# A change to a kernel

A Trainium2 kernel in raw Bass. Each change is traced through the code before it is run; then its result is given, and at the end why.

## The inputs

From the reference program:

~~~python
kernel_name = 'mk_flamingo_gated_d2_seqx_r8_46d15c'
~~~

The reference program's inputs, by name, type and shape:

~~~text
x: float32 [2, 256, 128]
ctx_1024: float32 [2, 512, 128]
mask_1x1xSxS2_bk0: bool [1, 1, 256, 512]
mask_BxSxS2_bk1: bool [2, 256, 512]
g_xattn: float32 [2]
g_ffn: float32 [2]
L0_xattn_Wq: float32 [128, 128]
L0_xattn_bq: float32 [128]
L0_xattn_Wk: float32 [128, 128]
L0_xattn_bk: float32 [128]
L0_xattn_Wv: float32 [128, 128]
L0_xattn_bv: float32 [128]
L0_xattn_Wo: float32 [128, 128]
L0_xattn_bo: float32 [128]
L0_ffn_weight: float32 [128, 128]
L1_xattn_W_Q: float32 [1024, 128]
L1_xattn_b_Q: float32 [1024]
L1_xattn_W_K: float32 [1024, 128]
L1_xattn_b_K: float32 [1024]
L1_xattn_W_V: float32 [1024, 128]
L1_xattn_b_V: float32 [1024]
L1_xattn_W_out: float32 [128, 1024]
L1_xattn_b_out: float32 [128]
L1_ffn_Wg: float32 [128, 32]
L1_ffn_W1: float32 [32, 128, 64]
L1_ffn_W2: float32 [32, 64, 128]
L1_ffn_W3: float32 [32, 128, 64]
L1_ffn_Ws1: float32 [128, 128]
L1_ffn_Ws2: float32 [128, 128]
L1_ffn_Ws3: float32 [128, 128]
~~~

## The kernel

This version passes the check below. Parts that the changes do not touch are left out, as marked.

~~~python
import concourse.bass as bass
from concourse import mybir
from contextlib import ExitStack
F32 = mybir.dt.float32
F32R = mybir.dt.float32r
BF16 = mybir.dt.bfloat16
U8 = mybir.dt.uint8
ALU = mybir.AluOpType
ACT = mybir.ActivationFunctionType
X = mybir.AxisListType.X
P = 128
B, SQ, SK = 2, 256, 512
TOK = B * SQ
NT = TOK // P
NC = B * SK // P
NQ = SQ // P
NK = SK // P
LN_EPS = 1e-5
COL, NCOLS = {}, 0
# ... lines 20 to 23 left out
EXPERTS, HID, TOP = 32, 64, 4
CAP = 4 * TOK * TOP // EXPERTS
PAIRS = EXPERTS // 2
HALVES = PAIRS + 1
# ... lines 28 to 31 left out
NKQ = 3
class Block:
    def __init__(self, m, layer, b, g, first):
        self.m, self.layer, self.b, self.g, self.first = m, layer, b, g, first
        self.heads, self.width, self.depth = ((4, 32, 8), (2, 64, 64))[layer]
        self.groups = (4, 8)[layer]
# ... lines 38 to 41 left out
        self.copy_at = self.mix_at + (2 if layer == 1 and not last else 1)
        self.out_at = self.copy_at + 1
def make_blocks():
    blocks, first = [], 0
    for layer in range(2):
        for b in range(B):
            for g in range((4, 8)[layer]):
                blocks.append(Block(len(blocks), layer, b, g, first))
                first = blocks[-1].end
# ... lines 51 to 59 stand in the diff
    for k in BLOCKS[8:]:
        plan.setdefault(k.first - 13, []).append(("k", k.m))
        plan.setdefault(k.first - 11, []).append(("q", k.m))
    for n, name in enumerate(("kn", "qn", "v0")):
        plan.setdefault(LN01_AT + 7 + n, []).append((name, 1))
    for two in range(8):
        for half in range(2):
            plan.setdefault(BLOCKS[8 + 2 * two].first - 4 + 4 * half, []).append(("v1", two, half))
    plan.setdefault(18, []).append(("turn_fw",))
    plan.setdefault(LN01_AT + 5, []).append(("ln", 0, 1))
    for b in range(B):
        for o, job in ((3, ("ln", 1, b)), (5, ("rotate", b)), (9, ("turn_xq", b)), (11, ("ffn", b)),
                       (15, ("ln", 2, b))):
            plan.setdefault(Y_DONE[0, b] + o, []).append(job)
    after = {}
# ... lines 75 to 81 stand in the diff
    place, count = {}, [0, 0]
    for j in order:
        i = 1 if j in last else number[j] % 2
        place[j] = (i, count[i])
        count[i] += 1
    highs, count = {}, 0
    for j in order:
        if j[0] in ("k", "q", "kn", "qn"):
            count += 1
            highs[j] = count
    return before, plan, after, number, place, highs
BEFORE, PLAN, AFTER, NUMBER, PLACE, HIGHS = make_plan()
# ... lines 94 to 99 stand in the diff
                    [("ctx", 0), ("ctx", 1)] + [("w1", g) for g in range(8)] + [("ctx", 2), ("ctx", 3)]))
EXPERT_PIECES = (slice(0, 6), slice(6, 12), slice(12, HALVES))
PIECES_FROM = 14
VALUES_AT = {4: (0, (0, 1, 2, 3)), 20: (1, (0,)), 22: (1, (1,)), 29: (1, (2,)), 37: (1, (3,))}
def mixes(k):
    return k.b + 1 if k.layer == 0 else k.m - 5
# ... lines 106 to 112 left out
def build(nc, a, out):
    ctx = ExitStack()
    with ctx:
        def sb(name, shape, dt=F32):
            return ctx.enter_context(nc.sbuf_tensor(name, shape, dt))
        def sem(name):
            return ctx.enter_context(nc.semaphore(name))
        bank = [ctx.enter_context(nc.psum_tensor(f"bank{i}", [P, 512], F32)) for i in range(8)]
        score_bank = bank[0:2]
# ... lines 122 to 128 stand in the diff
        lo_k, lo_q = cols[:, COL["lo_k"]], cols[:, COL["lo_q"]]
        lo_gate, gates = cols[:, COL["lo_gate"]], cols[:, COL["gates"]]
        bq00, bk00 = cols[:, COL["bq00"]], cols[:, COL["bk00"]]
        bq0, bk0, bv0, bq1, bk1, bv1 = (cols[:, COL[n]] for n in ("bq0", "bk0", "bv0", "bq1", "bk1", "bv1"))
        neg_half = cols[:, COL["neg_half"]]
        tanh_g = sb("tanh_g", [P, 4])
        warm = sb("warm", [P, 1])
        x_sb = sb("x_sb", [P, NT, P])
        xn = sb("xn", [P, NT, P])
        xnT = sb("xnT", [P, 2, TOK])
        x1_high = sb("x1_high", [P, TOK], F32R)
        x1_low = sb("x1_low", [P, TOK], F32R)
# ... lines 141 to 144 left out
        tmp = sb("tmp", [P, NQ, P])
# ... lines 146 to 160 left out
        we3 = shared[:, 0:HALVES * P].rearrange("p (e c) -> p e c", e=HALVES)
        parts = sb("parts", [P, 6144], F32R)
# ... lines 163 to 165 left out
        gateT = parts[:, 4096:4608]
        minus_bq0 = sb("minus_bq0", [P, 1])
        minus_bk0 = sb("minus_bk0", [P, 1])
        bo0 = sb("bo0", [P, P])
        w1_flat = sb("w1_flat", [P, 8 * 3 * P])
        w1_full = w1_flat[:, :].rearrange("p (g i c) -> p g i c", g=8, i=3)
        we1 = w1_flat[:, 0:HALVES * P].rearrange("p (e c) -> p e c", e=HALVES)
        w1_early = sb("w1_early", [P, 4, 2, 3, P], F32R)
# ... lines 174 to 176 left out
        bo1 = sb("bo1", [P, P])
        mask1 = sb("mask1", [P, B, NQ, SK], BF16)
        k1_high = sb("k1_high", [P, NKQ, SK], F32R)
        k1_low = sb("k1_low", [P, 2, SK], F32R)
        q1_split = sb("q1_split", [P, 2, 2, SQ], F32R)
        k1_both = sb("k1_both", [P, NKQ, 2, SK], F32R)
        high_k, high_q = k1_high[:, 2, :], x1_high[:, 0:SQ]
        q1 = sb("q1", [P, NKQ, 2, 2, SQ], F32R)
        q1_high, q1_both = q1[:, :, :, 0, :], q1[:, :, :, 1, :]
        small = sb("small", [P, 5 * P])
        fw, fq, fwT = (small[:, P * i:P * i + P] for i in range(3))
# ... lines 188 to 193 left out
        wg = sb("wg", [P, EXPERTS])
        we2 = sb("we2", [P, HALVES, P])
# ... lines 196 to 201 left out
        room = sb("room", [P, NQ])
        sel_b = sb("sel_b", [P, NT, EXPERTS], BF16)
        ex, sc, above, equal, run, sel, kept = (small[:, 64 * i:64 * i + 64].rearrange("p (t e) -> p t e", t=NQ) for i in range(7))
        wgt = small[:, 4 * P - 64:5 * P - 64].rearrange("p (t i e) -> p t i e", t=NQ, i=2)
# ... lines 206 to 212 stand in the diff
            return (w1_early if g < 4 else w1_late)[:, g % 4, n, :, :]
# ... lines 214 to 222 stand in the diff
        tanh_ready = sem("tanh_ready")
        fw_ready = sem("fw_ready")
        dve_step = sem("dve_step")
        var_ready = sem("var_ready")
# ... lines 227 to 229 left out
        scored = sem("scored")
        maxed = sem("maxed")
# ... lines 232 to 235 left out
        copied = [sem("copied0"), sem("copied1")]
        mixed = sem("mixed")
        mix_copied = sem("mix_copied")
        projected_out = sem("projected_out")
        job_done = sem("job_done")
        job_free = [sem("job_free0"), sem("job_free1")]
        half_done = sem("half_done")
# ... lines 243 to 250 left out
        x1_high_ready = sem("x1_high_ready")
# ... lines 252 to 254 left out
        y_used = sem("y_used")
# ... lines 256 to 258 left out
        spread_ready = sem("spread_ready")
        wgt_ready = sem("wgt_ready")
        gate_copied = sem("gate_copied")
        gateT_ready = sem("gateT_ready")
        u_ready = sem("u_ready")
        v_ready = sem("v_ready")
        g_ready = sem("g_ready")
# ... lines 266 to 271 stand in the diff
        def ln_tiles(n, b):
# ... lines 273 to 278 stand in the diff
        staged_q = nc.dram_tensor("staged_q", (B, P, 4, SQ), F32R, kind="Internal").ap()
        block = ctx.enter_context(nc.Block())
        @block.sync
        def _(sp):
            sp.dma_start(x_sb[:, 0:NQ, :], a["x"][:, 0:NQ, :]).then_inc(ld["x0"], 16)
            sp.dma_start(ctxT[:, 0:SK], a["ctxT"][:, 0:SK]).then_inc(ld["ctx0"], 16)
            sp.dma_start(m0_u8[:, :, :], a["mask0"]).then_inc(ld["m0"], 16)
            sp.dma_start(w0T[:, :, :], a["w0T"]).then_inc(ld["w0"], 16)
            sp.dma_start(x_sb[:, NQ:NT, :], a["x"][:, NQ:NT, :]).then_inc(ld["x1"], 16)
            sp.dma_start(ctxT[:, SK:2 * SK], a["ctxT"][:, SK:2 * SK]).then_inc(ld["ctx1"], 16)
            sp.dma_start(bo0[:, :], a["L0_xattn_bo"].partition_broadcast(P)).then_inc(ld["bo0"], 16)
            sp.dma_start(fw[:, :], a["L0_ffn_weight"]).then_inc(ld["fw"], 16)
            sp.dma_start(had[:, :], a["hadamard"]).then_inc(ld["had"], 16)
            def stage_k0(b):
                sp.wait_ge(*freed(("kn", b)))
# ... lines 294 to 335 left out
            def stack_k(k):
                i, s = k.m % 2, k.m % NKQ
                sp.wait_ge(*freed(("k", k.m)))
                sp.wait_ge(scored, BLOCKS[k.m - NKQ].end)
                for h in range(2):
                    sp.dma_start(k1_both[own[h], s, h, :].bitcast(F32), k1_low[own[h], i, :].bitcast(F32)).then_inc(k_stacked[s], 16)
                    sp.dma_start(k1_both[own[1 - h], s, h, :].bitcast(F32), k1_high[own[h], s, :].bitcast(F32)).then_inc(k_stacked[s], 16)
            def stack_q(k):
                i, s = k.m % 2, k.m % NKQ
                sp.wait_ge(*freed(("q", k.m)))
                sp.wait_ge(scored, BLOCKS[k.m - NKQ].end)
                for h in range(2):
                    sp.dma_start(q1[own[h], s, h, :, :].bitcast(F32),
                                 q1_split[own[h], i, 0, :].bitcast(F32).unsqueeze(1).to_broadcast([64, 2, SQ])).then_inc(q_stacked[s], 16)
                    sp.dma_start(q1_both[own[1 - h], s, h, :].bitcast(F32),
                                 q1_split[own[h], i, 1, :].bitcast(F32)).then_inc(q_stacked[s], 16)
            for t in sorted(PLAN):
                for j in PLAN[t]:
                    if j[0] in ("k", "q") and BLOCKS[j[1]].layer == 1:
# ... lines 355 to 366 stand in the diff
                             x_sb[:, NQ * b:NQ * b + NQ, :]).then_inc(stored, 16)
            sp.wait_ge(stored, 16 * B)
        @block.gpsimd
        def _(pool):
            late = [0]
            def publish_late(ins):
                late[0] += 1
                ins.then_inc(late_ready, 1)
                pool.wait_ge(late_ready, late[0])
            def rstd_of(n, b):
                pool.wait_ge(var_ready, LN[n, b] + 1)
                ts = ln_tiles(n, b)
                cols = slice(ts[0], ts[-1] + 1)
                pool.tensor_tensor(rstd[:, cols], veps[:, cols], neg_half[:, cols], ALU.pow).then_inc(rstd_ready, 1)
            def norm(u):
                pool.wait_ge(recipped, u + 1)
                p = probs[:, u % NP, :]
                pool.tensor_scalar(p, p, rsum[:, u % NCOL:u % NCOL + 1], 1.0, ALU.mult, ALU.mult).then_inc(normed, 1)
            splits = [0]
            def split(high, low, full, ready):
                splits[0] += 1
                pool.tensor_scalar(high, full, 1.0, 1.0, ALU.mult, ALU.mult).then_inc(split_step, 1)
                pool.wait_ge(split_step, splits[0])
                pool.tensor_tensor(low, full, high.bitcast(F32), ALU.subtract).then_inc(ready, 1)
            def split_part(what, n):
                if what == "ctx":
                    if n % 2 == 0:
                        pool.wait_ge(ld[f"ctx{n // 2}"], 16)
                    c = slice(n * SQ, (n + 1) * SQ)
                    split(ctx_high[:, c], ctx_low[:, c], ctxT[:, c], ctx_split)
                else:
                    pool.wait_ge(ld["w1"], 16)
# ... lines 399 to 404 stand in the diff
            rstd_of(0, 0)
            pool.wait_ge(ld["m0"], 16)
            pool.tensor_scalar(mask0[:, :, :], m0_u8[:, :, :], FAR, -FAR, ALU.mult, ALU.add).then_inc(mask_ready[0], 1)
            publish_late(pool.memset(q0[:, 1:4, :, :].bitcast(F32), 0.0))
# ... lines 409 to 411 left out
            def values(b, g):
                if b:
                    pool.wait_ge(mixed, g + 1)
                pool.wait_ge(*freed(("v0", b)))
                cols_of = [x[:, :, :].rearrange("p k (h j c) -> p k h j c", h=4, j=4)[:, :, :, g, :] for x in (val[:, g, :, :], v_flat)]
                pool.tensor_scalar(cols_of[0], cols_of[1], 1.0, 1.0, ALU.mult, ALU.mult).then_inc(val_ready, 1)
            for t in range(-LEAD, TOTAL):
                if 0 <= t + LEAD - 3 < TOTAL:
                    norm(t + LEAD - 3)
                if t in VALUES_AT:
                    b, groups = VALUES_AT[t]
                    for g in groups:
# ... lines 424 to 429 stand in the diff
                    if t == Y_DONE[0, b] + 1:
                        rstd_of(1, b)
                    if t == Y_DONE[0, b] + 13:
                        rstd_of(2, b)
                if t == Y_DONE[1, 0] + 2:
                    rstd_of(3, 0)
                if t >= 12 and t % 2 == 0 and t < 12 + 2 * B * NQ:
                    pool.wait_ge(ld["m1"], 16)
                    b, i = divmod((t - 12) // 2, NQ)
                    pool.tensor_scalar(mask1[:, b, i, :], m1_u8[:, b, i, :], -FAR, 0.0, ALU.mult,
                                       ALU.add).then_inc(mask_ready[1], 1)
                if t == TOTAL // 2 + 8:
                    pool.wait_ge(normed, t + LEAD - 2)
                    publish_late(pool.memset(ones32[:, :], 1.0))
                    publish_late(pool.memset(ones_b[:, :], 1.0))
                    publish_late(pool.affine_select(out=before_b[:, :], in_=ones_b[:, :], compare_op=ALU.is_gt,
# ... lines 446 to 452 stand in the diff
            act.dma_start(cols[:, :], a["cols"]).then_inc(ld["cols"], 16)
            act.dma_start(ident[:, :], a["ident"]).then_inc(ld["ident"], 16)
            def exp(u):
                act.wait_ge(maxed, u + 1)
# ... lines 457 to 463 left out
            def copy_turned(u):
                k, h, qt = unit(u)
                act.wait_ge(turned, u + 1)
                if k.m >= 2:
                    act.wait_ge(mixed, k.m - 1)
                act.activation(probsT[:, k.m % 2, h, :, qt * P:qt * P + P],
                               turn_bank[u % 2][:, :].rearrange("p (k q) -> p k q", q=P),
                               ACT.Copy).then_inc(copied[u % 2], 1)
# ... lines 472 to 478 left out
            def job(j):
# ... lines 480 to 484 left out
                if name in ("k", "q"):
                    k = BLOCKS[j[1]]
                    cols = SK if name == "k" else SQ
                    i, row = k.m % 2, slice(k.g, k.g + 1)
                    if k.layer == 0:
                        high, sign, bias = ((high_q, lo_q, minus_bq0), (high_k, lo_k, minus_bk0))[name == "k"]
                        act.wait_ge(minus_ready, 2)
                        act.activation(high, job_bank[:, 0:cols], ACT.Identity, bias=bias[:, 0:1],
                                       scale=sign[:, 0:1]).then_inc(high_ready, 1)
                        return
                    bias = (bq1, bk1)[name == "k"]
                    if name == "k":
                        act.wait_ge(scored, BLOCKS[k.m - NKQ].end)
                        high = k1_high[:, k.m % NKQ, :]
                    else:
# ... lines 500 to 503 left out
                        high = q1_split[:, i, 0, :]
                    act.activation(high, job_bank[:, 0:cols], ACT.Identity, bias=bias[:, row]).then_inc(high_ready, 1)
                elif name == "kn":
                    act.activation(k1_high[:, j[1], :], job_bank[:, :], ACT.Identity, bias=bk0[:, 0:1]).then_inc(high_ready, 1)
                elif name == "qn":
                    act.activation(q1_split[:, j[1], 0, :], job_bank[:, 0:SQ], ACT.Identity, bias=bq0[:, 0:1]).then_inc(high_ready, 1)
                elif name == "ln":
                    ts = ln_tiles(*j[1:])
# ... lines 512 to 517 stand in the diff
                    act.activation(xh[:, :, :].rearrange("p t c -> p (t c)"), job_bank[:, 0:SQ], ACT.Copy).then_inc(free, 1)
                elif name == "turn_fw":
                    act.activation(fwT[:, :], job_bank[:, 0:P], ACT.Copy).then_inc(free, 1)
                elif name == "turn_xq":
                    act.activation(xqT[:, :], job_bank[:, 0:SQ], ACT.Copy).then_inc(free, 1)
                elif name == "logits":
                    act.wait_ge(lmax_ready, j[1] + 1)
                    for t in range(NQ):
                        ins = act.activation(ex[:, t, :], job_bank[:, t * EXPERTS:(t + 1) * EXPERTS], ACT.Exp,
                                             bias=lg[:, t:t + 1], accum_out=ls[:, t:t + 1])
                        ins.then_inc(*((free, 1) if t == NQ - 1 else (half_done, 1)))
                elif name == "turn_gate":
                    act.activation(gate_full[:, :], job_bank[0:2 * EXPERTS, 0:SQ], ACT.Copy).then_inc(gate_copied, 1)
                    act.activation(gate_hi[:, :], job_bank[0:2 * EXPERTS, 0:SQ], ACT.Copy).then_inc(free, 1)
            act.wait_ge(warm_ready, 1)
            act.activation(warm[:, :], warm[:, :], ACT.Exp)
            act.wait_ge(ld["cols"], 16)
            for j in BEFORE:
                job(j)
            act.activation(tanh_g[:, :], gates[:, :], ACT.Tanh).then_inc(tanh_ready, 1)
            def attend(t):
                for k in BLOCKS:
                    if t == k.copy_at and (k.layer or k.g == 3):
                        mix_copy(k)
                for j in PLAN.get(t - 1, ()):
                    job(j)
                if 0 <= t + LEAD - 2 < TOTAL:
                    exp(t + LEAD - 2)
                if 0 <= t - 1 < TOTAL and on_act(t - 1):
# ... lines 547 to 572 stand in the diff
            def step(ins):
                steps[0] += 1
                ins.then_inc(dve_step, 1)
                dve.wait_ge(dve_step, steps[0])
            def steps_of(instructions):
                for ins in instructions:
                    steps[0] += 1
                    ins.then_inc(dve_step, 1)
                dve.wait_ge(dve_step, steps[0])
            def ln_stats(n, b):
# ... lines 583 to 585 left out
                cols = slice(ts[0], ts[-1] + 1)
                dve.tensor_scalar(veps[:, cols], mv[:, cols, 1], LN_EPS, None, ALU.add).then_inc(var_ready, 1)
            def ln_norm(n, b):
                dve.wait_ge(rstd_ready, LN[n, b] + 1)
                for t in ln_tiles(n, b):
                    dve.tensor_scalar(xn[:, t, :], x_sb[:, t, :], mv[:, t, 0:1], rstd[:, t:t + 1],
# ... lines 592 to 598 stand in the diff
                dve.scalar_tensor_tensor(out=x, in0=y, scalar=tanh_g[:, gate:gate + 1], in1=x,
                                         op0=ALU.mult, op1=ALU.add).then_inc(y_used, 1)
                dve.wait_ge(y_used, 2 * layer + b + 1)
            def mask_max(u):
                k, h, qt = unit(u)
                dve.wait_ge(scored, u + 1)
# ... lines 605 to 608 left out
                dve.tensor_tensor_reduce(out=masked[:, u % NS, :], in0=score_bank[u % 2][:, :], in1=mask,
                                         scale=-float(k.depth) ** -0.5, scalar=3.0e38, op0=ALU.add, op1=ALU.min,
                                         accum_out=neg_max[:, c:c + 1]).then_inc(maxed, 1)
# ... lines 612 to 617 left out
            def copy_turned(u):
                k, h, qt = unit(u)
                dve.wait_ge(turned, u + 1)
                if k.m >= 2:
                    dve.wait_ge(mixed, k.m - 1)
                dve.tensor_copy(probsT[:, k.m % 2, h, :, qt * P:qt * P + P],
                                turn_bank[u % 2][:, :].rearrange("p (k q) -> p k q", q=P)).then_inc(copied[u % 2], 1)
            def job(j):
                name, n = j[0], NUMBER[j]
                job_bank, free = job_banks[PLACE[j][0]], job_free[PLACE[j][0]]
                if name == "v0":
                    dve.wait_ge(job_done, n + 1)
# ... lines 630 to 632 left out
                elif name in ("kn", "qn"):
                    dve.wait_ge(high_ready, HIGHS[j])
                    if name == "kn":
                        low, bank_in, bias, high = k1_low[:, j[1], :], job_bank[:, :], bk0, k1_high[:, j[1], :]
                    else:
                        low, bank_in, bias, high = q1_split[:, j[1], 1, :], job_bank[:, 0:SQ], bq0, q1_split[:, j[1], 0, :]
                    dve.scalar_tensor_tensor(out=low, in0=bank_in, scalar=bias[:, 0:1], in1=high.bitcast(F32),
                                             op0=ALU.add, op1=ALU.subtract).then_inc(free, 1)
                elif name == "v1":
                    two, half = j[1:]
                    dve.wait_ge(job_done, n + 1)
                    if two >= 1:
# ... lines 645 to 652 stand in the diff
                    k = BLOCKS[j[1]]
                    i, row = k.m % 2, slice(k.g, k.g + 1)
                    if k.layer == 0:
                        dve.wait_ge(high_ready, HIGHS[j])
                        if name == "k":
                            dve.scalar_tensor_tensor(out=k0[:, 0, :], in0=job_bank[:, :], scalar=bk00[:, 0:1], in1=high_k.bitcast(F32),
                                                     op0=ALU.add, op1=ALU.add).then_inc(free, 1)
                            return
                        for h in range(4):
                            r = slice(32 * h, 32 * h + 32)
                            ins = dve.scalar_tensor_tensor(out=q0[r, 0, h, :], in0=job_bank[r, 0:SQ], scalar=bq00[r, 0:1],
                                                           in1=high_q[r, :].bitcast(F32), op0=ALU.add, op1=ALU.add)
                            ins.then_inc(q0_ready if h < 3 else free, 1)
                        return
                    dve.wait_ge(high_ready, HIGHS[j])
                    if name == "k":
# ... lines 669 to 672 left out
                        low, bank_in, bias, high = k1_low[:, i, :], job_bank[:, :], bk1, k1_high[:, k.m % NKQ, :]
                    else:
# ... lines 675 to 678 left out
                        low, bank_in, bias, high = q1_split[:, i, 1, :], job_bank[:, 0:SQ], bq1, q1_split[:, i, 0, :]
# ... lines 680 to 795 left out
            for t in range(-LEAD, EXPERTS_AT):
# ... lines 797 to 804 left out
                if 0 <= t - 1 < TOTAL and not on_act(t - 1):
                    copy_turned(t - 1)
                if t in (11, 12, 13):
                    ternary(t - 11)
                if t == LN01_AT:
                    dve.wait_ge(ld["x1"], 16)
                    ln_stats(0, 1)
                if t == LN01_AT + 2:
                    ln_norm(0, 1)
# ... lines 814 to 838 stand in the diff
                for t, src in enumerate(tiles):
                    ins = pe.transpose(dst[0:rows, t * P:t * P + P], src, ident[:, :])
                return ins
            def three(dst, high, low, moving_high, moving_low):
                pe.matmul(dst, high, moving_high, start=True, stop=False)
                pe.matmul(dst, high, moving_low, start=False, stop=False)
                return pe.matmul(dst, low, moving_high, start=False, stop=True)
            def job(j):
# ... lines 847 to 850 left out
                if name in ("k", "q"):
                    k = BLOCKS[j[1]]
                    if k.layer == 1:
                        pe.wait_ge(w1_split, k.g + 1)
                        high, low = (w1_part(n, k.g)[:, 0 if name == "q" else 1, :] for n in range(2))
                        if name == "q":
                            pe.wait_ge(*freed(("ln", 2, k.b)))
                            c = slice(k.b * SQ, k.b * SQ + SQ)
                            ins = three(job_bank[:, 0:SQ], high, low, x1_high[:, c], x1_low[:, c])
                        else:
                            pe.wait_ge(ctx_split, 2 * k.b + 2)
                            c = slice(k.b * SK, k.b * SK + SK)
                            ins = three(job_bank[:, :], high, low, ctx_high[:, c], ctx_low[:, c])
# ... lines 864 to 866 left out
                    if name == "q":
                        pe.wait_ge(*freed(("ln", 0, 0)))
                        ins = pe.matmul(job_bank[:, 0:SQ], w00T[:, 0, :], xnT[:, 0, 0:SQ], start=True, stop=True)
# ... lines 870 to 961 left out
            def mix(k):
# ... lines 963 to 977 left out
                for i in range(NK):
                    for h in range(k.heads):
                        ins = pe.matmul(mix_bank[w * h:w * h + w, 0:SQ], v[:, i, w * h:w * h + w],
                                        probsT[:, k.m % 2, h, i, :], start=(first and i == 0), stop=(last and i == NK - 1))
                ins.then_inc(mixed, 1)
            def project_out(k):
# ... lines 984 to 989 left out
                for t in range(NQ):
                    c = k.b * SQ + t * P
                    ins = pe.matmul(y_bank[:, c:c + P], mixT[:, n % 2, t * P:t * P + P],
# ... lines 993 to 996 left out
            for j in BEFORE:
                if j[0] == "ln":
                    pe.wait_ge(ld["ident"], 16)
                job(j)
            def attend(t):
                if 0 <= t + LEAD < TOTAL:
                    scores(t + LEAD)
                for j in PLAN.get(t, ()):
                    job(j)
                for k in BLOCKS:
                    if t == k.mix_at:
                        mix(k)
                    if t == k.out_at and (k.layer or k.g == 3):
                        project_out(k)
                if 0 <= t < TOTAL:
# ... lines 1012 to 1057 stand in the diff
    new["x"] = f["x"].reshape(NT, P, P).transpose(1, 0, 2)
    new["ctxT"] = f["ctx_1024"].reshape(B * SK, P).T
    new["mask0"] = f["mask_1x1xSxS2_bk0"].reshape(NQ, P, SK).transpose(1, 0, 2)
    new["mask1"] = f["mask_BxSxS2_bk1"].reshape(B, NQ, P, SK).transpose(2, 0, 1, 3)
    w00T = np.empty((P, 2, P), np.float32)
    for i, n in enumerate(("L0_xattn_Wq", "L0_xattn_Wk")):
# ... lines 1064 to 1071 left out
    w1 = np.empty((P, 8, 3, P), np.float32)
# ... lines 1073 to 1081 left out
    cols = np.zeros((P, NCOLS), np.float32)
# ... lines 1083 to 1097 left out
    had = np.array([[1.0]])
    while had.shape[0] < P:
        had = np.block([[had, had], [had, -had]])
# ... lines 1101 to 1120 left out
~~~

## The check

Each version is built for the chip and then run in the instruction-level simulator with its race detector on. The run must end, and the outputs must be finite and agree with the reference within bounds. A version can fail by a data race, a semaphore race, a deadlock, NaN or inf, wrong values, a read of memory that it has not written, or a refusal by the build. The simulator fills memory that was never written with NaN and refuses most reads of bytes that still belong to an earlier tile. The race detector takes semaphore waits and drains, with what follows from them, as order. Queue order serves between TensorE's matmuls and transposes, except in the row-tile case below; on another engine it does not order a compute instruction's write after an earlier compute instruction's read, whatever the distance. It also counts as data races, when nothing orders them, two engines on one PSUM bank and 32-partition quadrant, reads included; two matmuls from different row tiles of one tiling mode into one bank and quadrant; and two Pool instructions in which different Q7 cores both read or both write the same 16 partitions, the cores being counted from each operand's start partition. A wait on an engine's compute instruction covers its earlier compute instructions. Most reads of SBUF or PSUM bytes last written under another tensor's name are refused, padding included.

## Change 1, to the kernel above

~~~diff
--- before.py
+++ after.py
@@ -51,9 +51,14 @@
     return blocks
 BLOCKS = make_blocks()
 TOTAL = BLOCKS[-1].end
-EXPERTS_AT = TOTAL + 2
+EXPERTS_AT = TOTAL - 1
+QUADS = PAIRS // 2
+STEPS = QUADS + 1
 LN01_AT = 6
 Y_DONE = {(k.layer, k.b): k.out_at + 1 for k in BLOCKS if k.g == k.groups - 1}
+LATE_JOBS = {"ln": 3, "logits": 5, "rank": 10, "turn_gate": 11}
+LATE_ROUTER = {0: (0, 1), 2: (3,), 5: (6,), 7: (8,), 8: (9,), 9: (10,), 10: (12,), 12: (14,)}
+TANH_FROM = (Y_DONE[1, 1] + LATE_JOBS["logits"] + 1 - EXPERTS_AT) // 2 + 1
 def make_plan():
     before = [("k", 0), ("kn", 0), ("ln", 0, 0), ("q", 0), ("qn", 0)]
     plan = {1: [("v0", 0)]}
@@ -75,7 +80,10 @@
     for o, name in ((4, "ln"), (6, "logits"), (11, "rank"), (13, "turn_gate")):
         for b in range(B):
             job = (name, 3, b) if name == "ln" else (name, b)
-            (after if b else plan).setdefault(Y_DONE[1, b] + o, []).append(job)
+            if b:
+                after.setdefault(Y_DONE[1, b] + LATE_JOBS[name], []).append(job)
+            else:
+                plan.setdefault(Y_DONE[1, b] + o, []).append(job)
     order = before + [j for t in sorted(plan) for j in plan[t]] + [j for o in sorted(after) for j in after[o]]
     number = {j: n for n, j in enumerate(order)}
     last = [j for o in after for j in after[o]]
@@ -94,6 +102,8 @@
 MORE_ON_ACT = (36, 46, 48, 68, 70, 78, 80, 102, 110, 112)
 SPREAD_STEP = 8
 SPREAD_AT = [122 + i for i in range(EXPERTS // SPREAD_STEP)]
+WEIGHTS_AT = dict(zip((90, 93, 96, 99, 102, 106, 109, 112, 115, 118, 122, 123, 124, 125, 126, 127), range(16)))
+WEIGHTS_LATER = {0: (16, 17, 18, 19), 1: (20, 21), 2: (22, 23), 3: (24, 25, 26)}
 def on_act(u):
     return u % 2 == 1 or u in MORE_ON_ACT
 SPLIT_AT = dict(zip((22, 32, 42, 49, 54, 58, 62, 66, 70, 74, 77, 80),
@@ -122,7 +132,7 @@
         turn_bank = bank[2:4]
         mix_bank, y_bank = bank[4], bank[7]
         job_banks = bank[5:7]
-        u_bank, v_bank, g_bank, moe_bank = bank[0:2], bank[2:4], bank[5], (bank[4], bank[7])
+        u_bank, v_bank, g_bank, moe_bank = (bank[0], bank[2]), (bank[1], bank[3]), bank[5], (bank[4], bank[7])
         ident = sb("ident", [P, P])
         had = sb("had", [P, P])
         cols = sb("cols", [P, NCOLS])
@@ -206,7 +216,8 @@
         ones32 = sb("ones32", [P, EXPERTS])
         ones_b = sb("ones_b", [P, P], BF16)
         before_b = sb("before_b", [P, P], BF16)
-        gate_hi = x1_low[0:2 * EXPERTS, 0:SQ]
+        early = w1_early[:, :, :, :, :].rearrange("p g n i c -> p (g n i c)")
+        gate_hi = early[0:2 * EXPERTS, 2816:3072]
         gate_full = xqT[0:2 * EXPERTS, :]
         spread = ctx_parts[:, :, :].rearrange("p n c -> p (n c)").rearrange("p (e h) -> p e h", h=HID)
         def w1_part(n, g):
@@ -214,9 +225,23 @@
         def w1_values(n, g):
             return (w1_early if g < 4 else w1_late)[:, g % 4:g % 4 + 2, n, 2, :]
         flat = probsT[:, :, :, :, :].rearrange("p a h k q -> p (a h k q)")
-        silu, prod, hidT = (flat[:, 2 * SQ * i:2 * SQ * (i + 1)].rearrange("p (i t) -> p i t", i=2) for i in range(3))
+        silu, prod, hidT = (flat[:, c:c + 4 * SQ].rearrange("p (i t) -> p i t", i=2) for c in (2048, 3072, 6144))
+        q1_flat = q1[:, :, :, :, :].rearrange("p s h n q -> p (s h n q)")
+        hid_high, hid_low = (q1_flat[:, 4 * SQ * i:4 * SQ * (i + 1)].rearrange("p (i t) -> p i t", i=2) for i in range(2))
+        yT = tmp[:, :, :].rearrange("p t c -> p (t c)")
+        k_flat = k1_both[:, :, :, :].rearrange("p s h k -> p (s h k)")
+        h_flat = k1_high[:, :, :].rearrange("p s k -> p (s k)")
+        l_flat = k1_low[:, :, :].rearrange("p i k -> p (i k)")
+        homes = ([parts[:, c:c + 512] for c in (3072, 3584, 4608, 5120, 5632)] + [early[:, c:c + 512] for c in range(0, 2560, 512)]
+                 + [parts[:, c:c + 512] for c in range(0, 3072, 512)] + [k_flat[:, c:c + 512] for c in range(0, 3072, 512)]
+                 + [h_flat[:, c:c + 512] for c in range(0, 1024, 512)] + [l_flat[:, c:c + 256] for c in range(0, 768, 256)])
+        def expert_part(low, which, p):
+            d, i = divmod(p, 2)
+            home = homes[3 * d + which]
+            c = (256 if p < PAIRS else 128) * low + i * P
+            return home[:, c:c + P]
         ld = {n: sem("ld_" + n) for n in (
-            "x0", "x1", "ctx0", "ctx1", "cols", "ident", "had", "w00", "w0", "bo0", "m0", "w1", "bo1", "m1", "fw", "wg", "moe")}
+            "x0", "x1", "ctx0", "ctx1", "cols", "ident", "had", "w00", "w0", "bo0", "m0", "w1", "bo1", "m1", "fw", "wg", "moe0", "moe1", "moe2")}
         late_ready = sem("late_ready")
         warm_ready = sem("warm_ready")
         mask_ready = [sem("mask0_ready"), sem("mask1_ready")]
@@ -266,6 +291,11 @@
         silu_ready = sem("silu_ready")
         prod_ready = sem("prod_ready")
         hid_ready = sem("hid_ready")
+        high_hid_ready = sem("high_hid_ready")
+        low_hid_ready = sem("low_hid_ready")
+        weights_split = sem("weights_split")
+        yT_ready = sem("yT_ready")
+        y_turned = sem("y_turned")
         down_done = sem("down_done")
         stored = sem("stored")
         LN = {(0, 0): 0, (0, 1): 1, (1, 0): 2, (2, 0): 3, (1, 1): 4, (2, 1): 5, (3, 0): 6, (3, 1): 7}
@@ -273,6 +303,9 @@
             return range(NQ * b, NQ * b + NQ)
         def xn_count(n, b):
             return NQ * (LN[n, b] + 1)
+        def jobs_done(groups):
+            return 1 + max(n for j, n in NUMBER.items() if (j[0] in ("k", "q") and j[1] - 16 in groups)
+                           or (j[0] == "v1" and 2 * j[1] - 8 in groups))
         def freed(job):
             return job_free[PLACE[job][0]], PLACE[job][1] + 1
         staged_k = nc.dram_tensor("staged_k", (B, P, 4, SK), F32R, kind="Internal").ap()
@@ -355,12 +388,12 @@
                         (stack_k if j[0] == "k" else stack_q)(BLOCKS[j[1]])
                         n = j[1] - PIECES_FROM
                         if j[0] == "q" and 0 <= n < 9:
-                            w, name, part = (we1, we3, we2)[n // 3], ("we1", "we3", "we2")[n // 3], EXPERT_PIECES[n % 3]
+                            w, name, part = (we1, we3, we2)[n % 3], ("we1", "we3", "we2")[n % 3], EXPERT_PIECES[n // 3]
                             sp.wait_ge(projected_out, B)
                             sp.wait_ge(ctx_split, 2 * B)
                             sp.wait_ge(w1_split, 8)
                             sp.wait_ge(mask_ready[1], B * NQ)
-                            sp.dma_start(w[:, part, :], a[name][:, part, :]).then_inc(ld["moe"], 16)
+                            sp.dma_start(w[:, part, :], a[name][:, part, :]).then_inc(ld[f"moe{n // 3}"], 16)
             for b in range(B):
                 sp.wait_ge(y_used, 5 + b)
                 sp.dma_start(out.rearrange("b (t p) d -> p b t d", p=P)[:, b, :, :],
@@ -399,6 +432,29 @@
                     if n == 4:
                         pool.wait_ge(scored, TOTAL // 2)
                     split(w1_part(0, n), w1_part(1, n), w1_full[:, n, :, :], w1_split)
+            def split_weights(n):
+                d, which = divmod(n, 3)
+                pool.wait_ge(ld[f"moe{d // 3}"], 48)
+                if n < 5:
+                    pool.wait_ge(scored, TOTAL // 2)
+                elif n < 10:
+                    pool.wait_ge(job_done, jobs_done(range(4)))
+                elif n < 16:
+                    pool.wait_ge(job_done, jobs_done(range(8)))
+                else:
+                    pool.wait_ge(scored, TOTAL)
+                w = (we1, we3, we2)[which][:, 2 * d:min(2 * d + 2, HALVES), :].rearrange("p e c -> p (e c)")
+                half = w.shape[-1]
+                split(homes[n][:, 0:half], homes[n][:, half:2 * half], w, weights_split)
+            def low_hid(e):
+                if e == 2 * STEPS - 1:
+                    return
+                cols = 2 * SQ if e % STEPS < QUADS else SQ
+                pool.wait_ge(high_hid_ready, e + 1)
+                if e >= 2:
+                    pool.wait_ge(down_done, e - 1)
+                pool.tensor_tensor(hid_low[:, e % 2, 0:cols], hidT[:, e % 2, 0:cols], hid_high[:, e % 2, 0:cols].bitcast(F32),
+                                   ALU.subtract).then_inc(low_hid_ready, 1)
             pool.memset(warm[:, :], 0.0).then_inc(warm_ready, 1)
             publish_late(pool.memset(q0[:, 0, :, :].bitcast(F32), 0.0))
             pool.wait_ge(ld["cols"], 16)
@@ -424,6 +480,8 @@
                         values(b, g)
                 if t in SPLIT_AT:
                     split_part(*SPLIT_AT[t])
+                if t in WEIGHTS_AT:
+                    split_weights(WEIGHTS_AT[t])
                 if t == LN01_AT + 1:
                     rstd_of(0, 1)
                 for b in range(B):
@@ -446,7 +504,12 @@
                                                     fill=0.0, base=0, pattern=[[1, P]], channel_multiplier=-1))
                     pool.wait_ge(scored, TOTAL // 2)
                     publish_late(pool.memset(gateT[64:P, :].bitcast(F32), 0.0))
-            rstd_of(3, 1)
+            for e in range(2 * STEPS):
+                for n in WEIGHTS_LATER.get(e, ()):
+                    split_weights(n)
+                if e == 2:
+                    rstd_of(3, 1)
+                low_hid(e)
         @block.scalar
         def _(act):
             act.dma_start(w00T[:, :, :], a["w00T"]).then_inc(ld["w00"], 16)
@@ -512,6 +575,9 @@
                     c = slice(ts[0] * P, (ts[-1] + 1) * P)
                     if j[1] == 2:
                         act.activation(x1_high[:, c], job_bank[:, 0:SQ], ACT.Copy).then_inc(x1_high_ready, 1)
+                    elif j[1] == 3:
+                        act.activation(xnT[:, 0, c], job_bank[:, 0:SQ], ACT.Copy).then_inc(half_done, 1)
+                        act.activation(x1_high[:, c], job_bank[:, 0:SQ], ACT.Copy).then_inc(x1_high_ready, 1)
                     else:
                         act.activation(xnT[:, j[1] % 3, c], job_bank[:, 0:SQ], ACT.Copy).then_inc(free, 1)
                 elif name == "rotate":
@@ -547,26 +613,41 @@
                     copy_turned(t - 1)
             for t in range(-LEAD, EXPERTS_AT):
                 attend(t)
-                if t in SPREAD_AT:
-                    act.wait_ge(job_done, NUMBER["v1", 7, 1] + 1)
-                    e = SPREAD_AT.index(t) * SPREAD_STEP
-                    for half in range(2):
-                        rows, c = slice(EXPERTS * half, EXPERTS * (half + 1)), EXPERTS * half + e
-                        act.activation(spread[rows, e:e + SPREAD_STEP, :],
-                                       ident[rows, c:c + SPREAD_STEP].unsqueeze(2).to_broadcast([EXPERTS, SPREAD_STEP, HID]),
-                                       ACT.Copy).then_inc(spread_ready, 1)
+                if t == EXPERTS_AT - 1:
+                    act.activation(warm[:, :], warm[:, :], ACT.Silu)
+            def high_hid(e):
+                cols = 2 * SQ if e % STEPS < QUADS else SQ
+                act.wait_ge(hid_ready, e + 1)
+                if e >= 2:
+                    act.wait_ge(down_done, e - 1)
+                act.activation(hid_high[:, e % 2, 0:cols], hidT[:, e % 2, 0:cols], ACT.Copy).then_inc(high_hid_ready, 1)
+            def copy_y(b):
+                act.wait_ge(down_done, (b + 1) * STEPS)
+                if b:
+                    act.wait_ge(y_turned, b)
+                act.activation(yT, moe_bank[b][:, 0:SQ], ACT.Copy).then_inc(yT_ready, 1)
             for b in range(B):
                 for p in range(HALVES):
-                    n = b * HALVES + p
+                    e, n = b * STEPS + p // 2, b * HALVES + p
                     if b == 0:
                         attend(EXPERTS_AT + p)
-                    act.wait_ge(u_ready, n + 1)
-                    if n >= 2:
-                        act.wait_ge(hid_ready, n - 1)
-                    act.activation(silu[:, n % 2, :], u_bank[n % 2][:, 0:SQ], ACT.Silu).then_inc(silu_ready, 1)
-                    if b == 0:
-                        for j in AFTER.get(EXPERTS_AT + p - 1, ()):
-                            job(j)
+                    if p % 2 == 0:
+                        wide = 2 * SQ if p < PAIRS else SQ
+                        act.wait_ge(u_ready, e + 1)
+                        if e >= 2:
+                            act.wait_ge(hid_ready, e - 1)
+                        if e < TANH_FROM:
+                            act.activation(silu[:, e % 2, 0:wide], u_bank[e % 2][:, 0:wide], ACT.Silu).then_inc(silu_ready, 1)
+                        else:
+                            act.activation(silu[:, e % 2, 0:wide], u_bank[e % 2][:, 0:wide], ACT.Tanh, scale=0.5).then_inc(silu_ready, 1)
+                        if e >= 1:
+                            high_hid(e - 1)
+                    for j in AFTER.get(EXPERTS_AT + n - 1, ()):
+                        job(j)
+                    if n == HALVES + 4:
+                        copy_y(0)
+            high_hid(2 * STEPS - 1)
+            copy_y(1)
         @block.vector
         def _(dve):
             steps = [0]
@@ -592,7 +673,7 @@
                                       ALU.subtract, ALU.mult).then_inc(xn_ready, 1)
             def add_y(layer, b, bias, gate):
                 x = x_sb[:, NQ * b:NQ * b + NQ, :]
-                y = (moe_bank[b][:, 0:SQ] if layer == 2 else y_bank[:, b * SQ:b * SQ + SQ]).rearrange("p (t c) -> p t c", c=P)
+                y = (job_banks[1][:, 0:SQ] if layer == 2 else y_bank[:, b * SQ:b * SQ + SQ]).rearrange("p (t c) -> p t c", c=P)
                 if bias is not None:
                     step(dve.tensor_tensor(tmp[:, :, :], y, bias[:, :].unsqueeze(1).to_broadcast([P, NQ, P]), ALU.add))
                     y = tmp[:, :, :]
@@ -645,8 +726,8 @@
                         dve.wait_ge(mixed, 8 if two < NV1 else 8 + 2 * (two - NV1 + 1))
                     dve.tensor_copy(val1[:, two % NV1, 2 * half:2 * half + 2, :],
                                     job_bank[:, :].rearrange("p (k c) -> p k c", k=2)).then_inc(free, 1)
-                elif name == "ln" and j[1] == 2:
-                    dve.wait_ge(x1_high_ready, j[2] + 1)
+                elif name == "ln" and j[1] >= 2:
+                    dve.wait_ge(x1_high_ready, 2 * (j[1] - 2) + j[2] + 1)
                     c = slice(j[2] * SQ, (j[2] + 1) * SQ)
                     dve.tensor_tensor(x1_low[:, c], job_bank[:, 0:SQ], x1_high[:, c].bitcast(F32), ALU.subtract).then_inc(free, 1)
                 elif name in ("k", "q"):
@@ -814,25 +895,53 @@
                 for b in range(B):
                     feed_forward(b, t - Y_DONE[0, b])
                 router(0, t - Y_DONE[1, 0])
+                if t in SPREAD_AT:
+                    dve.wait_ge(job_done, NUMBER["v1", 7, 1] + 1)
+                    first = SPREAD_AT.index(t) * SPREAD_STEP
+                    for half in range(2):
+                        rows, c = slice(EXPERTS * half, EXPERTS * (half + 1)), EXPERTS * half + first
+                        dve.tensor_copy(spread[rows, first:first + SPREAD_STEP, :],
+                                        ident[rows, c:c + SPREAD_STEP].unsqueeze(2).to_broadcast([EXPERTS, SPREAD_STEP, HID])
+                                        ).then_inc(spread_ready, 1)
+            def gate_hidden(e):
+                i, cols = e % 2, 2 * SQ if e % STEPS < QUADS else SQ
+                u, v, s, p, hid = u_bank[i][:, 0:cols], v_bank[i][:, 0:cols], silu[:, i, 0:cols], prod[:, i, 0:cols], hidT[:, i, 0:cols]
+                dve.wait_ge(silu_ready, e + 1)
+                if e >= TANH_FROM:
+                    step(dve.scalar_tensor_tensor(out=s, in0=s, scalar=1.0, in1=u, op0=ALU.add, op1=ALU.mult))
+                dve.wait_ge(v_ready, e + 1)
+                scale = 0.5 if e >= TANH_FROM else 1.0
+                if e >= 2:
+                    dve.wait_ge(low_hid_ready, e - 1)
+                if cols == SQ:
+                    dve.scalar_tensor_tensor(out=hid, in0=v, scalar=scale, in1=s, op0=ALU.mult, op1=ALU.mult).then_inc(hid_ready, 1)
+                    return
+                step(dve.scalar_tensor_tensor(out=p, in0=v, scalar=scale, in1=s, op0=ALU.mult, op1=ALU.mult))
+                dve.wait_ge(g_ready, e + 1 - e // STEPS)
+                dve.tensor_tensor(hid, g_bank[:, 0:cols], p, ALU.mult).then_inc(hid_ready, 1)
             for b in range(B):
                 for p in range(HALVES):
-                    n = b * HALVES + p
-                    i = n % 2
-                    dve.wait_ge(silu_ready, n + 1)
-                    dve.wait_ge(v_ready, n + 1)
-                    if n >= 2:
-                        dve.wait_ge(down_done, n - 1)
-                    if p < PAIRS:
-                        dve.tensor_tensor(prod[:, i, :], v_bank[i][:, 0:SQ], silu[:, i, :], ALU.mult).then_inc(prod_ready, 1)
-                        dve.wait_ge(g_ready, b * PAIRS + p + 1)
-                        dve.wait_ge(prod_ready, b * PAIRS + p + 1)
-                        dve.tensor_tensor(hidT[:, i, :], g_bank[:, 0:SQ], prod[:, i, :], ALU.mult).then_inc(hid_ready, 1)
-                    else:
-                        dve.tensor_tensor(hidT[:, i, :], v_bank[i][:, 0:SQ], silu[:, i, :], ALU.mult).then_inc(hid_ready, 1)
+                    e, n = b * STEPS + p // 2, b * HALVES + p
+                    if p % 2 or p == PAIRS:
+                        gate_hidden(e)
+                    for j in AFTER.get(EXPERTS_AT + n - 1, ()):
+                        job(j)
+                    for o in LATE_ROUTER.get(EXPERTS_AT + n - Y_DONE[1, 1], ()):
+                        router(1, o)
                     if b == 0:
-                        router(1, EXPERTS_AT + p - Y_DONE[1, 1])
-                dve.wait_ge(down_done, (b + 1) * HALVES)
-                add_y(2, b, None, 3)
+                        t = EXPERTS_AT + p
+                        if 0 <= t - 1 < TOTAL and not on_act(t - 1):
+                            copy_turned(t - 1)
+                    if n == HALVES + 5:
+                        dve.wait_ge(y_turned, 1)
+                        add_y(2, 0, None, 3)
+            e = 2 * STEPS - 1
+            dve.wait_ge(high_hid_ready, e + 1)
+            dve.wait_ge(down_done, e - 1)
+            dve.tensor_tensor(hid_low[:, e % 2, 0:SQ], hidT[:, e % 2, 0:SQ], hid_high[:, e % 2, 0:SQ].bitcast(F32),
+                              ALU.subtract).then_inc(low_hid_ready, 1)
+            dve.wait_ge(y_turned, 2)
+            add_y(2, 1, None, 3)
         @block.tensor
         def _(pe):
             def turn_tiles(dst, tiles, rows=P):
@@ -1012,46 +1121,83 @@
                     turn(t)
             for t in range(-LEAD, EXPERTS_AT):
                 attend(t)
-            def down(n):
-                b, p = divmod(n, HALVES)
-                pe.wait_ge(hid_ready, n + 1)
-                for t in range(NQ):
-                    ins = pe.matmul(moe_bank[b][:, t * P:t * P + P], hidT[:, n % 2, t * P:t * P + P], we2[:, p, :],
-                                    start=(p == 0 and t == 0), stop=(p == PAIRS), skip_group_check=True)
+            def up(e, which, out, ready):
+                b, d = divmod(e, STEPS)
+                c = slice(b * SQ, b * SQ + SQ)
+                if b == 0:
+                    pe.wait_ge(weights_split, 3 * d + which + 1)
+                if e >= 2:
+                    pe.wait_ge(hid_ready, e - 1)
+                for i, p in enumerate(range(2 * d, min(2 * d + 2, HALVES))):
+                    ins = three(out[e % 2][:, i * SQ:(i + 1) * SQ], expert_part(0, which, p), expert_part(1, which, p),
+                                x1_high[:, c], x1_low[:, c])
+                ins.then_inc(ready, 1)
+            def gates_of(e):
+                b, d = divmod(e, STEPS)
+                pe.wait_ge(gateT_ready, b + 1)
+                if e >= 1:
+                    pe.wait_ge(hid_ready, e)
+                if e == 0:
+                    pe.wait_ge(spread_ready, 2 * len(SPREAD_AT))
+                for i, p in enumerate((2 * d, 2 * d + 1)):
+                    ins = pe.matmul(g_bank[:, i * SQ:(i + 1) * SQ], spread[:, 2 * p:2 * p + 2, :].rearrange("p e h -> p (e h)"),
+                                    gateT[:, b * SQ:b * SQ + SQ], start=True, stop=True)
+                ins.then_inc(g_ready, 1)
+            def down(e):
+                b, d = divmod(e, STEPS)
+                if e == 0:
+                    pe.wait_ge(mix_copied, mixes(BLOCKS[-1]))
+                if d == 0 and b:
+                    pe.wait_ge(y_used, 4)
+                if b == 0:
+                    pe.wait_ge(weights_split, 3 * d + 3)
+                pe.wait_ge(high_hid_ready, e + 1)
+                pe.wait_ge(low_hid_ready, e + 1)
+                y = moe_bank[b][:, 0:SQ]
+                for i, p in enumerate(range(2 * d, min(2 * d + 2, HALVES))):
+                    high, low = (hid[:, e % 2, i * SQ:(i + 1) * SQ] for hid in (hid_high, hid_low))
+                    w_high, w_low = expert_part(0, 2, p), expert_part(1, 2, p)
+                    pe.matmul(y, w_high, high, start=(p == 0), stop=False, skip_group_check=True)
+                    pe.matmul(y, w_low, high, start=False, stop=False, skip_group_check=True)
+                    ins = pe.matmul(y, w_high, low, start=False, stop=(p == PAIRS), skip_group_check=True)
                 ins.then_inc(down_done, 1)
-            pe.wait_ge(maxed, TOTAL)
-            for i in range(2):
-                pe.wait_ge(copied[i], TOTAL // 2)
-            pe.wait_ge(spread_ready, 2 * len(SPREAD_AT))
-            pe.wait_ge(ld["moe"], 16 * 9)
+            def turn_y(b):
+                pe.wait_ge(yT_ready, b + 1)
+                if b:
+                    pe.wait_ge(y_used, 5)
+                turn_tiles(job_banks[1], [tmp[:, t, :] for t in range(NQ)]).then_inc(y_turned, 1)
+            last0 = [j for j in NUMBER if PLACE[j] == (0, max(c for i, c in PLACE.values() if i == 0))][0]
             for b in range(B):
-                xT = xnT[:, 0, b * SQ:b * SQ + SQ]
                 for p in range(HALVES):
-                    n = b * HALVES + p
-                    i = n % 2
+                    e, n = b * STEPS + p // 2, b * HALVES + p
                     if b == 0:
                         attend(EXPERTS_AT + p)
                     if n == 0:
-                        pe.wait_ge(gateT_ready, 1)
-                    if n >= 2:
-                        pe.wait_ge(silu_ready, n - 1)
-                    pe.matmul(u_bank[i][:, 0:SQ], we1[:, p, :], xT, start=True, stop=True).then_inc(u_ready, 1)
-                    if n >= 2:
-                        pe.wait_ge(hid_ready, n - 1)
-                    pe.matmul(v_bank[i][:, 0:SQ], we3[:, p, :], xT, start=True, stop=True).then_inc(v_ready, 1)
-                    if p < PAIRS:
-                        if p == 0:
-                            pe.wait_ge(gateT_ready, b + 1)
-                        if n >= 1:
-                            pe.wait_ge(hid_ready, n)
-                        pe.matmul(g_bank[:, 0:SQ], spread[:, 2 * p:2 * p + 2, :].rearrange("p e h -> p (e h)"),
-                                  gateT[:, b * SQ:b * SQ + SQ], start=True, stop=True).then_inc(g_ready, 1)
-                    if n >= 1:
-                        down(n - 1)
-                    if b == 0:
-                        for j in AFTER.get(EXPERTS_AT + p, ()):
-                            job(j)
-            down(B * HALVES - 1)
+                        pe.wait_ge(maxed, TOTAL)
+                        pe.wait_ge(*freed(("ln", 3, 0)))
+                    if n == 2:
+                        pe.wait_ge(copied[0], TOTAL // 2)
+                    if n == 3:
+                        pe.wait_ge(copied[1], TOTAL // 2)
+                    if p % 2 == 0:
+                        up(e, 0, u_bank, u_ready)
+                    if p % 2 or p == PAIRS:
+                        up(e, 1, v_bank, v_ready)
+                        if p < PAIRS:
+                            if n == 1:
+                                pe.wait_ge(*freed(last0))
+                            gates_of(e)
+                        if e >= 2:
+                            down(e - 2)
+                    if n == HALVES + 5:
+                        turn_y(0)
+                    for j in AFTER.get(EXPERTS_AT + n, ()):
+                        if j == ("ln", 3, 1):
+                            pe.wait_ge(*freed(("logits", 0)))
+                        job(j)
+            down(2 * STEPS - 2)
+            down(2 * STEPS - 1)
+            turn_y(1)
 def lay_out(inputs, np):
     f = {n: np.asarray(v) for n, v in inputs.items()}
     new = {}
~~~

### Trace

**Step 1. The hunks in order.**
- Constants: `EXPERTS_AT` 130 to 127 (TOTAL = 8·8 + 16·4 = 128); `QUADS` 8, `STEPS` 9; late job and router offsets.
- `make_plan`: batch 1's late jobs use `LATE_JOBS`.
- `WEIGHTS_AT`, `WEIGHTS_LATER`: splits 0..15 in the loop, 16..26 after it.
- Banks: u = 0, 2; v = 1, 3.
- `gate_hi` moves to `early` 2816:3072. silu/prod/hidT are 1024 wide; hid_high/hid_low lie in q1, yT in tmp; 27 `homes`.
- Semaphores: moe0..2 and five new ones.
- SP: piece order and the moe semaphores.
- Pool: `split_weights`, `low_hid`, later `rstd_of(3, 1)`.
- ACT: `ln` 3 also writes x1_high; Silu then Tanh; `high_hid`, `copy_y`.
- DVE: x1_low for layer 3, spread, `gate_hidden`, a last `low_hid_ready` increment, `add_y` from bank 6.
- PE: `up`, `gates_of`, `down`, `turn_y`.

**Step 2. Do the probsT overlays hit live data?** silu is 2048:3072, prod 3072:4096, hidT 6144:7168. Layer 1 has two heads, so it uses 0:2048 and 4096:6144 at 1024 per head. They are disjoint, and layer 0's reads ended behind `mixed`.

**Step 3. Homes.** Per step `homes[3 * d + which]` gives 27 entries. Full ones hold 256 high and 256 low; the last three hold 128 and 128. The parts list skips 4096:4608, which is gateT. `early` homes end at 2560, below gate_hi at 2816. Splits 5..9 wait for group 0..3 jobs; the last is v1 two=5 half 1 at t = 104, before 106. Splits 10..15 wait for the job at t = 120, before 122. Splits 16 and up wait for `scored` 128, which follows the stacking DMAs into k1_both and their reads of k1_high and k1_low. The lines placing other views in parts are left out; the waits are consistent with what is visible.

**Step 4. Do the weights land before the split?** Piece n//3 signals `moe{n // 3}`, three DMAs of 16 each, and `pool.wait_ge(ld[f"moe{d // 3}"], 48)` needs all three. Pieces 0:6, 6:12 and 12:17 are d = 0..2, 3..5 and 6..8. Full counts on separate semaphores are what the Trainium skill's DMA page requires.

**Step 5. Banks at the handover.** u(0) on bank 0 and v(0) on bank 1 follow `pe.wait_ge(maxed, TOTAL)`. u(1) on bank 2 and v(1) on bank 3 follow `copied[0]` and `copied[1]` at 64. Gates on bank 5 follow `freed(last0)`. down(0) on bank 4 waits for `mix_copied`; down(9) on bank 7 waits for `y_used` 4. Every one has a wait.

**Step 6. x1_high, x1_low and the ln 3 job.** ACT writes xnT, then x1_high with `x1_high_ready`; DVE waits 2·(3−2)+b+1 = 3 or 4 and then frees. The free therefore covers both ACT copies. PE waits for `freed(("ln", 3, 0))` at n = 0. For b = 1 the wait would be in the logits job, whose lines are left out. Any waiter on `half_done` is also not shown.

**Step 7. Arithmetic.** Tanh gives s = (tanh(u/2)+1)·u, then 0.5·v·s, which is v·silu(u). `down` yields [d, token], three products per part, cleared only at p = 0; `turn_y` turns it back to [token, d]. The values are right.

**Step 8. Deadlock on the Pool's order?** Splits 16..19 precede low_hid(0), which PE needs first in down(0) at n = 5; they need only `scored` 128 and loaded pieces. `rstd_of(3, 1)` at e = 2 needs DVE's late statistics; low_hid(2) is first needed by gate_hidden(4) at n = 9. If Y_DONE[1, 1] is 132 (mix_at is left out), the statistics run at n = 5. No cycle shows.

**Step 9. Output tail.** copy_y(0) at n = 21 waits for `down_done` 9, issued at n = 20. turn_y(0) at n = 22 waits for `yT_ready` 1; DVE follows with `y_turned` 1. For b = 1, copy_y waits for `y_turned` 1 and turn_y for `y_used` 5. Buffers tmp and bank 6 are covered.

**Step 10. Who increments `low_hid_ready`?** Pool's `low_hid(e)` does for e = 0..16, returning at `if e == 2 * STEPS - 1`. For e = 17 DVE does, after `dve.wait_ge(high_hid_ready, e + 1)` (18) and `dve.wait_ge(down_done, e - 1)` (16). PE's down(16) waits for `low_hid_ready` 17 and down(17) for 18. Is DVE's increment ordered after Pool's for e = 16?

Follow DVE's sources. high_hid(17) on ACT waits for `hid_ready` 18 and `down_done` 16. `hid_ready` 18 comes from gate_hidden(17), which waits for `low_hid_ready` 16, reached by Pool's low_hid(15). `down_done` 16 is down(15), which also waits only for 16. PE issues down(15) inside the loop at p = 16, with down(16) after the loop. No edge reaches low_hid(16).

Pool's low_hid(16) needs `high_hid_ready` 17 and `down_done` 15. So with the count at 16, both Pool's e = 16 and DVE's e = 17 may be pending, and either raises it to 17. PE's wait for 17 in down(16) can be met by DVE's increment, and PE would then read hid_low slot 0 while Pool still writes it. The same missing edge is thus a possible data race on hid_low slot 0.

**Step 11. Other shared counts.** `spread_ready` is now DVE alone. `job_free` has ACT and DVE, chained through PE's bank reuse. `weights_split`, `high_hid_ready` and `yT_ready` have one engine each.

**Step 12. Weighing.** Everything up to the last expert step appears ordered. The fault is at `low_hid_ready`, with two unordered incrementers from different engines around the wait for 17. The forecast is a semaphore race there; on the expected timing Pool comes first, so wrong values are less likely, and a data race report on the same bytes is the next candidate.

Verdict before the run: it fails with a semaphore race (chance of passing: 12 in 100).

### Result

The version failed with a semaphore race.

~~~text
SemaphoreRace: PE (I-6146) waits for semaphore $181 low_hid_ready >= 17, which can be met by Pool (I-924) (incremented it to 17) and also by DVE (I-3445) (incremented it to 18): on hardware the wait may pass after either.
~~~

## Trying a fix

Step 10 found it: PE's `low_hid_ready >= 17` in `down(16)` is reachable by Pool's `low_hid(16)` or DVE's closing increment, seen at 18. DVE must wait for Pool's 17 first; a wait there keeps the change's split of work.

~~~diff
--- before.py
+++ after.py
@@ -938,4 +938,5 @@
             e = 2 * STEPS - 1
             dve.wait_ge(high_hid_ready, e + 1)
+            dve.wait_ge(low_hid_ready, e)
             dve.wait_ge(down_done, e - 1)
             dve.tensor_tensor(hid_low[:, e % 2, 0:SQ], hidT[:, e % 2, 0:SQ], hid_high[:, e % 2, 0:SQ].bitcast(F32),
~~~

With e = 17 the new wait asks for 17, which Pool's e = 0..16 alone supply, so DVE's 18th increment follows all that PE's wait for 17 counts. Pool's last step needs `high_hid_ready` 17 and `down_done` 15, neither behind DVE's wait, so no cycle forms. The main remaining risk is a second fault hidden by the first: left-out waiters on `half_done`, or numerical bounds. Chance of passing: 84 in 100.

The patched version passed the check.

The run confirms that the wait for 17 before DVE's last increment leaves PE's wait one source; the patched version was not run on a chip. The patch cures the fault. It gives up a possible overlap: DVE's residual for e = 17 in slot 1 now starts after Pool's for e = 16 in slot 0, an order that the count needs and the data do not. The try names left-out waiters on `half_done` only as a risk.

## Why change 1 failed

The rule that decides is the check's own: a wait for at least a count races when it can also be met by an increment that is ordered neither after the wait nor after the increments that the wait counted. Before the change `hid_ready` was raised by DVE alone, and `down` waited for it, so no second engine could meet that wait.

A chip could be harmed too. The Trainium skill's architecture overview says the engines are independent and synchronise only through semaphores. PE could pass on DVE's increment and read `hid_low` slot 0 while Pool still writes it, getting residuals of e = 14. That order is not run.

The trace in hindsight. Step 10 decided it, and it holds: it named the wait for 17, both incrementers and the missing edge. Step 8's position for `Y_DONE[1, 1]` rested on the left-out `mix_at`, as it said; step 6's logits wait and `half_done` waiter, and step 3's other views in `parts`, also rested on left-out lines. The passing run of the patched version settles these doubts for the simulator only. Step 10's second fault, the possible data race on `hid_low` slot 0, is gone with the first: in the patched version only Pool's increment can make 17, so `down(16)` starts after Pool's write.

To carry over. When the last trip of a loop moves to another engine but keeps incrementing the same semaphore, check, for each wait that the old engine's increments are to meet, that the new engine's increment is ordered after that wait or after the increments that it counts; walk the new engine's waits back and see which count they really require.
